# A change to a kernel

A Trainium2 kernel in raw Bass. Each change is traced through the code before it is run; then its result is given, and at the end why.

## The inputs

From the reference program:

~~~python
kernel_name = 'mk_perceiver_d1_seqx_r2_6412f3'
~~~

The reference program's inputs, by name, type and shape:

~~~text
x: float32 [1, 512, 1024]
ctx_512: float32 [1, 8192, 256]
L0_xattn_Wq: float32 [1024, 1024]
L0_xattn_Wkv_expand: float32 [2048, 256]
L0_xattn_Wout: float32 [1024, 1024]
L0_attn_w_gate: float32 [5632, 1024]
L0_attn_norm_gate: float32 [1024]
L0_attn_w_down: float32 [1024, 2816]
L0_attn_norm_down: float32 [2816]
L0_ffn_rms_weight: float32 [1024]
L0_ffn_router_w: float32 [1024, 8]
L0_ffn_w_gate: float32 [8, 1024, 512]
L0_ffn_w_up: float32 [8, 1024, 512]
L0_ffn_w_down: float32 [8, 512, 1024]
L0_ffn_sw_gate: float32 [1024, 512]
L0_ffn_sw_up: float32 [1024, 512]
L0_ffn_sw_down: float32 [512, 1024]
~~~

## The kernel

This version passes the check below. Parts that the changes do not touch are left out, as marked.

~~~python
from contextlib import ExitStack
import concourse.bass as bass
from concourse import mybir
P = 128
TOK, DM, LAT = 512, 1024, 256
NT = TOK // P
KD = DM // P
KL = LAT // P
NH, HD = 16, 64
NPAIR = NH // 2
FB, KB = 2816, 22
GC, GW = 11, 256
NE, FE, KE = 8, 512, 4
NGRP = NE + 1
RAW = 2048
NABS = 2 * GC + GC
NS = 3
MAXT = NS + (2 * TOK // P + NE - 1)
XT_TILES = MAXT + 2
HEAD = ((0, 0), (0, 1), (0, 2), (1, 0), (1, 1), (1, 2), (0, 3), (1, 3))
BLK0 = NS - 1
GATHER = (XT_TILES - BLK0) * P
# ... lines 23 to 28 left out
ZB = (0, 1, 4, 3)
NZERO = 2
WQA = 6
# ... lines 32 to 37 stand in the diff
RSQRT0 = 1597463007
HBLK = [(3, 0), (2, 512), (0, 896), (1, 1024)]
SOFF = dict(HBLK)
# ... lines 41 to 45 left out
i16, i32, u32 = mybir.dt.int16, mybir.dt.int32, mybir.dt.uint32
ALU, ACT, AX = mybir.AluOpType, mybir.ActivationFunctionType, mybir.AxisListType
def program(nc, x, ctxT, wv, wqk, wo, wbit, n_gate, n_down, n_rms, wrt, wmoe, out, rows_dram):
    es = ExitStack()
    with es:
# ... lines 51 to 55 left out
        class Region:
            def __init__(self, at):
                self.at = at
            def __call__(self, name, shape, dt):
                n = 2 if dt in (bf16, i16) else 4
                for s in shape[1:]:
                    n *= s
                t = nc.alloc_sbuf_tensor_at(name, shape, dt, offset=self.at)
# ... lines 64 to 82 left out
        RT = keep("RT", [P, 512], f32)
# ... lines 84 to 95 left out
        SW = RT[:, 28:30]
# ... lines 97 to 128 left out
        RA = [a(f"RA{j}", [P, RAW], f32) for j in range(5)]
        CTX = nc.alloc_sbuf_tensor_at("CTX", [P, KL, TOK], f32, offset=V.manual_sbuf_range[0])
        WVH = nc.alloc_sbuf_tensor_at("WVH", [P, KL, DM], f32r, offset=OTH.manual_sbuf_range[0])
        WVL = nc.alloc_sbuf_tensor_at("WVL", [P, KL, DM], f32r, offset=OTL.manual_sbuf_range[0])
        XN = [nc.alloc_sbuf_tensor_at(f"XN{t}", [P, DM], f32, offset=T.manual_sbuf_range[0])
              for t, T in enumerate((PR[0], PR[1], QH, KH))]
        w = [Region(T.manual_sbuf_range[0]) for T in (XTH, XTL, V, CTH, WQH)]
# ... lines 136 to 138 left out
        ZERO = last("ZERO", [P, DM // 2], f32)
        RX = [nc.alloc_sbuf_tensor_at(f"RX{j}", [P, RAW], f32, offset=T[0].manual_sbuf_range[0])
              for j, T in enumerate((PTH, PTL))]
        def at(name, shape, dt, offset):
            return Region(start + offset)(name, shape, dt)
        b = Region(start)
# ... lines 145 to 150 stand in the diff
        TG = [b(f"TG{s}", [P, KD, 2 * GW], bf16) for s in range(2)]
        z = Region(b.at)
        TD2 = b("TD2", [P, KB - 16, DM], bf16)
        HQT = [b(f"HQT{s}", [P, KB, P], bf16) for s in range(2)]
        ND = b("ND", [P, FB], f32)
        XQ = b("XQ", [P, KD, TOK], bf16)
        RD = b("RD", [P, RAW], f32)
        SG = [b(f"SG{t}", [P, GW], f32) for t in range(2)]
        assert b.at == RA[1].manual_sbuf_range[0]
        b.at = a.at
        SG += [b(f"SG{t}", [P, GW], f32) for t in (2, 3)]
# ... lines 162 to 164 left out
        JUNK = at("JUNK", [P, RAW], bf16, 83968)
        RB = RA[1:]
        c = Region(start)
        WH, WL = [None] * 3, [None] * 3
        WH[1:] = [c(f"WH{m}", [P, RAW * 2], f32r) for m in (1, 2)]
# ... lines 170 to 172 left out
        assert c.at == HB.manual_sbuf_range[0]
        WH[0] = c("WH0", [P, RAW * 2], f32r)
        WL[0] = c("WL0", [P, RAW * 2], f32r)
# ... lines 176 to 178 left out
        assert c.at == TG[0].manual_sbuf_range[0]
        WL[1:] = [c(f"WL{m}", [P, RAW * 2], f32r) for m in (1, 2)]
        YS = c("YS", [P, DM], f32)
        RC = RB + [c(f"RC{j}", [P, RAW], f32) for j in (4, 5)]
        H3 = c("H3", [P, NT, DM], f32)
        assert c.at == RA[1].manual_sbuf_range[0]
        HE = Region(a.at)("HE", [P, FE], f32)
# ... lines 186 to 192 stand in the diff
        H3T += [nc.alloc_sbuf_tensor_at(f"H3T{t}", [P, KD, P], f32, offset=T.manual_sbuf_range[0])
                for t, T in ((2, XG), (3, HTH))]
        g = Region(RC[0].manual_sbuf_range[0])
# ... lines 196 to 200 left out
        bank = [BK[i // 3][:, i % 3 * 512:i % 3 * 512 + 512] if i < 6 else BK[i - 4][:, :] for i in range(8)]
        S = {}
        def s(name):
            if name not in S:
                S[name] = sem(name)
            return S[name]
        for n in ("const", "v_eps", "sqrt", "ln",
                  "x_in0", "x_in1", "x_in2", "x_in3", "ctx_in", "norm_in",
                  "xn", "xt_pe", "xt_hi", "xt_lo", "ct_hi", "ct_lo", "wv_hi", "wv_lo", "v_pe", "v_ev", "wv_in",
                  "wq_hi", "wq_a", "q_pe", "k_pe", "q_hi", "q_lo", "k_hi", "k_lo", "vp_hi", "vp_lo", "s_pe",
                  "nmax", "exp", "rsum", "pn", "t_pe", "pt_hi", "pt_lo", "av_pe", "ot_hi", "ot_lo",
                  "nd_in", "nr_in", "gscale", "raw_d", "rnd_d", "rnd_o", "ternd", "hst", "hmx", "wo_hi", "wo_d", "wo_p", "x2",
                  "y_tile", "hnd", "wsum", "wsum_pe", "wscale", "zq", "zt_pe", "xq",
                  "rnd", "tern_a", "tern", "g_pe", "silu", "h", "hq", "ht_pe", "hqt", "d_pe", "x3", "sh_last",
                  "h3", "h3t_pe", "h3t_a", "h3t_d", "lg_pe", "lgs", "lgt_pe", "pos_rd", "top", "e1", "pos_pe", "cnt", "slots", "scat", "zero_in", "zero",
                  "dself",
                  "slots_m", "rows", "y_all", "m_hi", "e_in", "et_pe", "et_hi", "et_lo", "gate_pe", "up_pe", "esilu", "eh", "ht2_pe",
                  "ht_hi", "ht_lo", "y2_pe", "ys_a", "ys_d", "y_st", "fin_in0", "fin_in1", "fin_in2", "fin_in3", "fin", "out"):
# ... lines 219 to 223 left out
        in_b = [sem(f"raw_b{j}") for j in range(4)]
# ... lines 225 to 229 left out
        def three(e, dst, pairs, first, last):
            m, n = None, len(pairs)
            for i, (sh, sl, mh, ml) in enumerate(pairs):
                for j, (st, mv) in enumerate(((sh, mh), (sh, ml), (sl, mh))):
                    m = e.matmul(dst, st, mv, start=first and i == 0 and j == 0, stop=last and i == n - 1 and j == 2)
            return m
        def highs(e, dst, pairs, first=True):
            for i, (sh, mh, ml) in enumerate(pairs):
                e.matmul(dst, sh, mh, start=first and i == 0, stop=False)
                e.matmul(dst, sh, ml, start=False, stop=False)
        def lows(e, dst, pairs):
            for i, (sl, mh) in enumerate(pairs):
                m = e.matmul(dst, sl, mh, start=False, stop=i == len(pairs) - 1)
# ... lines 243 to 251 left out
        def col(k):
            return SM[:, 4 * k:4 * k + 4]
        def inv_sqrt(e, v, q, dst, sync_value):
# ... lines 255 to 257 left out
            o(e.reciprocal(dst, q))
            o(e.tensor_tensor(t, dst, dst, ALU.mult))
            o(e.tensor_tensor(t, t, v, ALU.mult))
            o(e.tensor_scalar(t, t, -0.5, 1.5, ALU.mult, ALU.add))
# ... lines 262 to 276 left out
        def layer_norm_stats(e):
# ... lines 278 to 290 left out
            e.scalar_tensor_tensor(out=col(1), in0=MV[:, :, 0:1].rearrange("p a b -> p (a b)"), scalar=-1.0,
                                   in1=col(0), op0=ALU.mult, op1=ALU.mult).then_inc(s("ln"), 1)
# ... lines 293 to 303 left out
        def _(e):
# ... lines 305 to 338 left out
            with e.Fori(5, NPAIR - 1) as c:
# ... lines 340 to 351 left out
            e.wait_ge(s("wo_d"), 1)
            sum_load(4, 3, None)
            e.wait_ge(s("wo_p"), 1)
            sum_load(3, 2, None)
            e.wait_ge(s("wo_p"), 2)
# ... lines 357 to 359 left out
            def bit_load(j, chunk, name, uses):
                e.wait_ge(s(name), uses)
                e.dma_start(RB[j][:, :], wbit[chunk]).then_inc(in_b[j], 16)
            def down_load(i, odd, waits):
                if waits is not None:
                    e.wait_ge(s("ternd"), waits)
                src = wbit[2 * GC + i] if isinstance(i, int) else \
# ... lines 367 to 402 stand in the diff
                        e.wait_ge(free_c[j], gi)
                    e.dma_start(RC[j][:, :], wmoe[bass.ds(gi * 6 + j, 1), :, :].rearrange("a p n -> p (a n)"))\
# ... lines 405 to 407 left out
            e.sem_inc(s("e_in"), 16 * NS)
            e.wait_ge(s("rows"), 1)
            e.dma_start(XG[:, :], rows_dram[P:2 * P, :]).then_inc(s("e_in"), 16)
            total = e.value_load(CNT[0:1, 31:32], min_val=NS + NE, max_val=MAXT)
            for i in range(NT - NS):
                row = e.snap((total - BLK0 + i) * P)
                e.dma_start(rows_dram[bass.ds(row, P), :], H3[:, NS + i, :]).then_inc(s("sh_rows"), 16)
            e.wait_ge(s("sh_rows"), 16 * (NT - NS))
            e.wait_ge(s("et_pe"), 2 * NS + 2)
            e.dma_start(XG[:, :], rows_dram[2 * P:3 * P, :]).then_inc(s("e_in"), 16)
            e.sem_inc(s("y_st"), 16 * (NS + 1))
            def tile(t):
                row, row2 = e.snap((t - NS) * P), e.snap((t - NS + 3) * P)
# ... lines 421 to 424 left out
            with e.Fori(1, NE) as gi:
                group_loads(gi + 1, False)
                n, t0 = group_of(e, gi)
                with e.Fori(0, n) as i:
# ... lines 429 to 433 left out
            with e.Fori(0, n) as i:
                tile(t0 + i)
            row = e.snap((total - NS) * P)
# ... lines 437 to 449 left out
        def _(e):
# ... lines 451 to 461 left out
            e.affine_select(out=TRI[:, :], in_=TRI[:, :], compare_op=ALU.is_gt, fill=0.0, base=0,
                            pattern=[[1, P]], channel_multiplier=-1).then_inc(s("const"), 1)
# ... lines 464 to 470 stand in the diff
            def w_split(c, first, second=False):
                for q, at in enumerate((slice(0, WQA * P), slice(WQA * P, STRIP))):
# ... lines 473 to 479 left out
                    e.tensor_tensor(hi.rearrange("p (a b) -> p a b", b=P), RA[0][:, at].rearrange("p (a b) -> p a b", b=P),
                                    ONEF[:, :].rearrange("p (a b) -> p a b", a=1).to_broadcast([P, (WQA, STRIP // P - WQA)[q], P]),
                                    ALU.mult).then_inc(s("wq_hi"), 1)
# ... lines 483 to 494 left out
            with e.Fori(2, NPAIR) as c:
                w_split(c, False)
                v_lo(c - 1)
            def wo_lo(m):
                e.wait_ge(s("wo_hi"), WO_ORDER.index(m) + 1)
                e.tensor_tensor(WOL[m][:, :, :], r3(RA[WO_SLOTS[m]][:, :], 2), WOH[m][:, :, :].bitcast(f32),
                                ALU.subtract).then_inc(s("wo_p"), 1)
            wo_lo(1)
# ... lines 503 to 511 stand in the diff
                e.tensor_tensor(HB[:, t, cs], HB[:, t, cs], ND[:, cs], ALU.mult).then_inc(s("hnd"), 1)
            e.wait_ge(s("nd_in"), 16)
            for t in range(NT):
                norm_down(t, t, 0, 2 * GW)
            with e.Fori(1, 4) as it:
                for t in range(NT):
                    norm_down(t, it * 4 + t, it * (2 * GW), 2 * GW)
            for t in range(NT):
# ... lines 520 to 525 stand in the diff
            for k in range(2):
                for t in range(NT):
# ... lines 528 to 534 left out
            for t in range(NT):
                for k, dst in enumerate((GA, GB)):
                    e.indirect_dma_start(dst[:, t, :], None, rows_dram[0:GATHER, :],
# ... lines 538 to 540 left out
        def _(e):
# ... lines 542 to 553 left out
            for t in range(NT):
                e.tensor_scalar(XN[t][:, :], XRES[:, t, :], col(0)[:, t:t + 1], col(1)[:, t:t + 1], ALU.mult, ALU.add)\
# ... lines 556 to 573 left out
            def q_split(c):
                e.wait_ge(s("q_hi"), c + 1)
                e.scalar_tensor_tensor(out=QL[:, :], in0=bank[6], scalar=HD ** -0.5, in1=QH[:, :].bitcast(f32),
                                       op0=ALU.mult, op1=ALU.subtract).then_inc(s("q_lo"), 1)
# ... lines 578 to 606 left out
            def wo_lo(m):
                e.wait_ge(s("wo_hi"), WO_ORDER.index(m) + 1)
                e.tensor_tensor(WOL[m][:, :, :], r3(RA[WO_SLOTS[m]][:, :], 2), WOH[m][:, :, :].bitcast(f32),
                                ALU.subtract).then_inc(s("wo_d"), 1)
# ... lines 611 to 635 left out
            def weight_scales():
                e.wait_ge(s("wsum_pe"), 1)
                o(e.tensor_scalar(MC[:, 0:1], bank[7][:, 0:1], 1.0 / (2 * FB * DM), 1e-5, ALU.mult, ALU.max))
                o(e.tensor_scalar(MC[:, 1:2], bank[7][:, 1:2], 1.0 / (FB * DM), 1e-5, ALU.mult, ALU.max))
                e.reciprocal(SW[:, :], MC[:, :]).then_inc(s("wscale"), 1)
            def gate_rows(t):
# ... lines 642 to 646 left out
                ins.then_inc(s("x2"), 1)
                e.wait_ge(s("x2"), t + 1)
# ... lines 649 to 652 left out
                o(e.scalar_tensor_tensor(out=zt[:, :], in0=XRES[:, t, :], scalar=col(1)[:, one], in1=NG[:, :],
                                         op0=ALU.add, op1=ALU.mult))
                o(e.tensor_reduce(col(6)[:, one], zt[:, :], AX.X, ALU.max, apply_absolute_value=True))
                inv_sqrt(e, col(2)[:, one], col(3)[:, one], col(5)[:, one], veps[0])
                o(e.tensor_scalar(col(7)[:, one], col(6)[:, one], col(5)[:, one], 1e-5, ALU.mult, ALU.max))
                o(e.reciprocal(col(8)[:, one], col(7)[:, one]))
                o(e.tensor_scalar(col(8)[:, one], col(8)[:, one], col(5)[:, one], 127.0, ALU.mult, ALU.mult))
                if t >= 2:
                    e.wait_ge(s("zt_pe"), t - 1)
                o(e.tensor_scalar(ZQ[t % 2][:, :].bitcast(i16), zt[:, :], col(8)[:, one], None, ALU.mult))
                e.tensor_copy(ZQ[t % 2][:, :], ZQ[t % 2][:, :].bitcast(i16)).then_inc(s("zq"), 1)
            def gate_scale(ts):
                e.tensor_scalar(col(9)[:, ts], col(7)[:, ts], MC[:, 0:1], 1.0 / 127.0, ALU.mult, ALU.mult)\
                    .then_inc(s("gscale"), 1)
# ... lines 667 to 670 left out
            e.tensor_reduce(WS[:, 0:1], ACCW[:, 0:2 * GC], AX.X, ALU.add)
            e.tensor_reduce(WS[:, 1:2], ACCW[:, 2 * GC:NABS], AX.X, ALU.add).then_inc(s("wsum"), 1)
            e.wait_ge(s("norm_in"), 32)
            weight_scales()
            gate_rows(0)
# ... lines 676 to 702 stand in the diff
                e.bn_stats(BH[:, t, bass.ds(u, 1), :].rearrange("p a b -> p (a b)"), HB[:, t, bass.ds(at, width)])\
                    .then_inc(s("hst"), 1)
            def unit_max(u, at, width):
                waits(e, ("hnd", u * 4 + 4))
# ... lines 707 to 760 stand in the diff
                e.wait_ge(s("hnd"), 20 + n + 1)
                e.tensor_reduce(AMAX[:, c - 4, t:t + 1], HB[:, t, c * GW:c * GW + GW], AX.X, ALU.max,
                                apply_absolute_value=True).then_inc(s("hmx"), 1)
            def hidden_scale(t0, n):
                two = slice(t0, t0 + n)
                e.wait_ge(s("hst"), 20 + 2 * (t0 + n))
                e.wait_ge(s("hmx"), 5 + 2 * (t0 + n))
# ... lines 768 to 774 left out
                o(e.tensor_tensor(x, mean, mean, ALU.mult))
                o(e.scalar_tensor_tensor(out=x, in0=var, scalar=1e-8, in1=x, op0=ALU.add, op1=ALU.add))
                o(e.tensor_scalar(SEED[:, two], x.bitcast(i32), 1, None, ALU.logical_shift_right))
                o(e.tensor_scalar(y.bitcast(i32), SEED[:, two], -1.0, float(RSQRT0), ALU.mult, ALU.add))
                for _ in range(3):
                    o(e.tensor_tensor(a, y, y, ALU.mult))
                    o(e.scalar_tensor_tensor(out=b, in0=a, scalar=-0.5, in1=x, op0=ALU.mult, op1=ALU.mult))
                    o(e.scalar_tensor_tensor(out=y, in0=b, scalar=1.5, in1=y, op0=ALU.add, op1=ALU.mult))
                o(e.tensor_tensor(col(13)[:, two], col(11)[:, two], y, ALU.mult))
                o(e.tensor_scalar(col(13)[:, two], col(13)[:, two], 1e-5, None, ALU.max))
                o(e.reciprocal(col(6)[:, two], col(13)[:, two]))
                e.tensor_scalar(col(8)[:, two], col(13)[:, two], MC[:, 1:2], 1.0 / 127.0, ALU.mult, ALU.mult)
                o(e.scalar_tensor_tensor(out=col(6)[:, two], in0=col(6)[:, two], scalar=127.0, in1=y, op0=ALU.mult,
                                         op1=ALU.mult))
            def hidden_integers(t):
                if t:
                    e.wait_ge(s("ht_pe"), 3 * t)
                for k0, k1 in HGRP if t == 0 else ((0, KB),):
                    at = slice(k0 * P, k1 * P)
                    o(e.tensor_scalar(HQ[:, at].bitcast(i16), HB[:, t, at], col(6)[:, t:t + 1], None, ALU.mult))
                    e.tensor_copy(HQ[:, at], HQ[:, at].bitcast(i16)).then_inc(s("hq"), 1)
            def second_residual(t):
                for q in range(2):
                    v = XRES[:, t, q * 512:q * 512 + 512]
                    e.wait_ge(s("d_pe"), 2 * t + q + 1)
                    ins = e.scalar_tensor_tensor(out=v, in0=bank[2 * (t % 2) + q], scalar=col(8)[:, t:t + 1], in1=v,
                                                 op0=ALU.mult, op1=ALU.add)
                ins.then_inc(s("x3"), 1)
# ... lines 803 to 814 left out
            def hidden(t):
                waits(e, ("esilu", t + 1), ("up_pe", t + 1))
                for q in range(2):
                    cs = slice(q * 256, q * 256 + 256)
                    e.tensor_tensor(HE[:, cs], bank[1][:, cs], SI[:, cs], ALU.mult).then_inc(s("eh"), 1)
# ... lines 820 to 844 left out
            def router_rows(t):
                one = slice(t, t + 1)
                tile_stats(e, t, 1e-6)
                e.sem_inc(s("v_eps"), 1)
                veps[0] += 1
                o(e.scalar_tensor_tensor(out=H3[:, t, :], in0=XRES[:, t, :], scalar=col(1)[:, one], in1=NR[:, :],
                                         op0=ALU.add, op1=ALU.mult))
                inv_sqrt(e, col(2)[:, one], col(3)[:, one], col(5)[:, one], veps[0])
                e.sem_inc(s("ln"), 1)
# ... lines 854 to 859 stand in the diff
            last_block(3)
            last_maximum(2)
# ... lines 862 to 872 stand in the diff
            hidden_integers(2)
            second_residual(0)
            hidden_integers(3)
            e.wait_ge(s("x3"), 1)
            e.wait_ge(s("nr_in"), 16)
            router_rows(0)
            for t in range(1, NT):
# ... lines 880 to 882 left out
                e.wait_ge(s("x3"), t + 1)
                router_rows(t)
# ... lines 885 to 889 left out
            router_evac(3)
            e.wait_ge(s("lg_pe"), 2)
# ... lines 892 to 897 stand in the diff
            o(e.tensor_copy(LG[:, :, :], bank[7][:, 0:32].rearrange("p (a b) -> p a b", a=NT)))
            for t in range(NT):
# ... lines 900 to 915 left out
            o(e.memset(CTF[:, 0:1], float(NS)))
            o(e.memset(CTF[:, 11:12], float(NS)))
# ... lines 918 to 926 left out
            for t in range(NT):
                ins = e.scalar_tensor_tensor(out=AT[:, t, :], in0=CTF[:, 11:19], scalar=float(P),
                                             in1=POS[:, 8 * t:8 * t + 8], op0=ALU.mult, op1=ALU.add)
            o(ins)
            for k in range(2):
                ins = e.tensor_tensor(SLM[:, k, :, :], AT[:, :, :], M0B[:, k, :, :], ALU.mult)
# ... lines 933 to 940 left out
            o(e.tensor_tensor(WT[:, 1, :], WT[:, 1, :], WT[:, 0, :], ALU.mult))
            for t in range(1, NS):
# ... lines 943 to 970 left out
            def routed(t, cs):
# ... lines 972 to 975 left out
                e.scalar_tensor_tensor(out=v, in0=GB[:, t, cs], scalar=WT[:, 1, t:t + 1], in1=v,
                                       op0=ALU.mult, op1=ALU.add).then_inc(s("fin"), 1)
# ... lines 978 to 984 left out
        def _(e):
            e.preload_act_table(ACT.Sqrt)
            e.wait_ge(s("ctx_in"), 16)
            e.activation(CTH[:, :, :], CTX[:, :, :], ACT.Copy).then_inc(s("ct_hi"), 1)
            for k in range(KL):
                e.wait_ge((s("wv_in"), in_a[0])[k], 16)
                e.activation(WVH[:, k, :], RA[0][:, k * DM:k * DM + DM], ACT.Copy).then_inc(s("wv_hi"), 1)
            def v_evac(n):
                t, q = divmod(n, 2)
                e.wait_ge(s("v_pe"), n + 1)
                e.activation(V[:, t, q * 512:q * 512 + 512], bank[VB[n % 4]], ACT.Copy).then_inc(s("v_ev"), 1)
# ... lines 996 to 1021 left out
            def k_split(c):
                e.wait_ge(s("k_pe"), c + 1)
                e.activation(KH[:, :], bank[7], ACT.Copy).then_inc(s("k_hi"), 1)
            def q_split(c):
                e.wait_ge(s("q_pe"), c + 1)
                e.activation(QH[:, :], bank[6], ACT.Copy, scale=HD ** -0.5).then_inc(s("q_hi"), 1)
            def values_hi(c):
                e.activation(VH[:, :, 0:3:2, :], V[:, :, bass.ds(c * P, P)].rearrange("p t (a b) -> p t a b", a=2),
                             ACT.Copy).then_inc(s("vp_hi"), 1)
# ... lines 1031 to 1038 left out
            def probs_hi(c):
                for h in range(2):
                    e.wait_ge(s("t_pe"), c * 2 + h + 1)
                    e.activation(PTH[h][:, :], STR[h][:, 0:STRIP], ACT.Copy).then_inc(s("pt_hi"), 1)
# ... lines 1043 to 1055 left out
            def wo_hi(m):
                j = WO_SLOTS[m]
                e.wait_ge(in_a[j], 16 * WO_IN[m])
                e.activation(WOH[m][:, :, :], r3(RA[j][:, :], 2), ACT.Copy).then_inc(s("wo_hi"), 1)
            def pair(c, more):
# ... lines 1061 to 1072 left out
                else:
                    wo_hi(0)
                    wo_hi(1)
# ... lines 1076 to 1079 left out
            with e.Fori(5, NPAIR - 1) as c:
# ... lines 1081 to 1083 left out
            wo_hi(3)
            probs_hi(NPAIR - 1)
            e.wait_ge(s("vp_lo"), NPAIR)
            wo_hi(2)
# ... lines 1088 to 1091 left out
            def rows_out(t):
                e.wait_ge(s("zt_pe"), t + 1)
                e.activation(XQ[:, :, t * P:t * P + P], r3(bank[ZB[t]].bitcast(bf16), 8), ACT.Copy)\
                    .then_inc(s("xq"), 1)
            def rounded(j, use):
# ... lines 1097 to 1108 stand in the diff
                e.wait_ge(s("rnd"), 2 * c + q + 1)
                e.activation(TX[c - 2][:, 4 * q:4 * q + 4, :].rearrange("p a b -> p (a b)"), RB16[j], ACT.Sign)\
                    .then_inc(s("tern_a"), 1)
            rounded(0, 0)
            root(e, col(2)[:, 0:1], col(3)[:, 0:1])
            for j in range(1, 4):
                rounded(j, 0)
            rows_out(0)
            root(e, col(2)[:, 1:2], col(3)[:, 1:2])
            rounded(0, 1)
            rounded(1, 1)
            rows_out(1)
            root(e, col(2)[:, 2:3], col(3)[:, 2:3])
            rounded(2, 1)
            rounded(3, 1)
            rows_out(2)
            e.wait_ge(s("y_tile"), NT)
            sign(2, 0)
            root(e, col(2)[:, 3:4], col(3)[:, 3:4])
# ... lines 1128 to 1135 stand in the diff
                    e.wait_ge(s("gscale"), 2)
                elif n == 0:
                    e.wait_ge(s("gscale"), 1)
                e.wait_ge(s("g_pe"), n + 2)
                if c:
# ... lines 1141 to 1188 stand in the diff
                    e.activation(HQT[t % 2][:, k0:k1, :], r3(bank[HTB[t][q]].bitcast(bf16)[:, 0:P * (k1 - k0)], k1 - k0),
                                 ACT.Copy).then_inc(s("hqt"), 1)
            def split(gi, t0, ms=(0, 1, 2), qs=(0, 1)):
                for m in ms:
                    if t0 is not None:
                        e.wait_ge(s(("gate_pe", "up_pe", "y2_pe")[m]), t0 + (m == 2))
                    for q in qs:
                        e.wait_ge(in_c[2 * m + q], gi * 16 + 16)
                        e.activation(WH[m][:, q * RAW:q * RAW + RAW], RC[2 * m + q][:, :], ACT.Copy)\
                            .then_inc(s("m_hi"), 1)
            def router_root(t):
                root(e, col(2)[:, t:t + 1], col(3)[:, t:t + 1])
            def router_scale(t):
                e.wait_ge(s("ln"), t + 2)
                e.activation(H3[:, t, :], H3[:, t, :], ACT.Copy, scale=col(5)[:, t:t + 1]).then_inc(s("h3"), 1)
            def router_rows(t):
                router_root(t)
                router_scale(t)
# ... lines 1207 to 1216 stand in the diff
            def rows_hi(t):
                for q in range(2):
                    e.wait_ge(s("et_pe"), t * 2 + q + 1)
                    e.activation(ETH[:, 4 * q:4 * q + 4, :], r3(bank[4 + q], 4), ACT.Copy).then_inc(s("et_hi"), 1)
            e.wait_ge(s("d_pe"), 2 * NT)
            split(0, None, (1,), (0,))
            rows_hi(0)
            for q in range(2):
                e.activation(H3T[0][:, 4 * q:4 * q + 4, :], r3(bank[HB3[0][q]], 4), ACT.Copy).then_inc(s("h3t_a"), 1)
            router_root(3)
            router_evac(1)
            split(0, None, (1,), (1,))
            router_scale(3)
# ... lines 1230 to 1233 left out
            def result(t):
                waits(e, ("y2_pe", t + 1), ("y_st", t * 16 + 16))
                e.activation(YS[:, 0:512], bank[2], ACT.Copy).then_inc(s("ys_a"), 1)
            def hidden(t, more=True):
                e.wait_ge(s("gate_pe"), t + 1)
                e.activation(SI[:, :], bank[0], ACT.Silu).then_inc(s("esilu"), 1)
                for q in range(2):
                    e.wait_ge(s("ht2_pe"), t * 2 + q + 1)
                    e.activation(HTH[:, 2 * q:2 * q + 2, :], r3(bank[6 + q][:, 0:256], 2), ACT.Copy)\
# ... lines 1243 to 1251 left out
            for t in range(1, NS):
                hidden(t)
            e.sem_inc(s("ys_a"), NS)
            split(1, NS)
            e.wait_ge(s("ys_d"), NS)
            e.wait_ge(s("cnt"), 1)
            with e.Fori(1, NE) as gi:
                n, t0 = group_of(e, gi)
                with e.Fori(0, n) as i:
# ... lines 1261 to 1271 left out
        def _(e):
# ... lines 1273 to 1378 left out
            e.wait_ge(s("wo_d"), 1)
            wout(0, 0, (0, 1), True, False)
            e.wait_ge(s("wo_p"), 1)
# ... lines 1382 to 1385 left out
            e.wait_ge(s("wo_d"), 2)
            wout(0, 1, (4, 5), False, False)
            wout(0, 0, (4, 5), False, False)
            e.wait_ge(s("wo_p"), 2)
# ... lines 1390 to 1402 left out
            def gate_block(weights, out, t):
                for k in range(KD):
                    m = e.matmul(bank[out], XQ[:, k, t * P:t * P + P], weights[:, k, :],
                                 start=k == 0, stop=k == KD - 1)
                m.then_inc(s("g_pe"), 1)
            def gate_group(c, p, weights, name, n):
                e.wait_ge(s(name), n)
                for t in range(NT):
# ... lines 1411 to 1435 stand in the diff
                    if t == 0 and q:
                        e.wait_ge(s("hq"), q + 1)
                    if HTW[t][q] is not None:
                        e.wait_ge(s("hqt"), HTW[t][q])
                    if t == 2 and q == 2:
                        e.wait_ge(s("h"), 8 + 36 + 5)
                    for k in range(k0, k1):
# ... lines 1443 to 1467 stand in the diff
                    e.wait_ge(s("x3"), t + 2)
                elif t == 3:
# ... lines 1470 to 1498 left out
            def rows_t(t, q, rows):
                if q == 0 and rows is None:
                    e.wait_ge(s("e_in"), t * 16 + 16)
                for k in range(4):
                    cs = slice((4 * q + k) * P, (4 * q + k + 1) * P)
                    m = e.transpose(bank[4 + q][:, k * P:k * P + P], XG[:, cs] if rows is None else rows[:, cs],
                                    IDF[:, :])
                m.then_inc(s("et_pe"), 1)
            def routing(step):
                if step == (0, 0):
                    logits(0)
                elif step == (0, 1):
# ... lines 1511 to 1619 left out
~~~

## The check

Each version is built for the chip and then run in the instruction-level simulator with its race detector on. The run must end, and the outputs must be finite and agree with the reference within bounds. A version can fail by a data race, a semaphore race, a deadlock, NaN or inf, wrong values, a read of memory that it has not written, or a refusal by the build. The simulator fills memory that was never written with NaN and refuses most reads of bytes that still belong to an earlier tile.

## Change 1, to the kernel above

~~~diff
--- before.py
+++ after.py
@@ -32,6 +32,7 @@
 HGRP = ((0, 8), (8, 16), (16, 22))
 WO_ORDER = (0, 1, 3, 2)
 TAIL = ((9, 0), (9, 1), (10, 0), (10, 1), (9, 2), (9, 3), (10, 2), (10, 3))
+DORD = (0, 1, 2, 3, 8, 9, 6, 7, 10)
 HTB = ((4, 5, 4), (4, 5, 4), (4, 5, 6), (4, 5, 6))
 HTW = ((None, None, 1), (3, None, 4), (6, 5, None), (7, 8, 9))
 MAGIC = 12582912.0
@@ -145,6 +146,8 @@
         TD1 = b("TD1", [P, 16, DM], bf16)
         TX = [nc.alloc_sbuf_tensor_at(f"TX{c}", [P, KD, 2 * GW], bf16, offset=T.manual_sbuf_range[0])
               for c, T in ((2, WOL[1]), (3, WOH[1]))]
+        def gate_buffer(c):
+            return TG[c % 4] if c % 4 < 2 else TX[c % 4 - 2]
         HQ = b("HQ", [P, FB], bf16)
         b.at = start + 38912
         HB = b("HB", [P, NT, FB], f32)
@@ -186,7 +189,7 @@
         RB16 = [RB[j][:, :].bitcast(i16)[:, 0:RAW] for j in range(4)]
         RD2 = nc.alloc_sbuf_tensor_at("RD2", [P, RAW], f32, offset=HQT[0].manual_sbuf_range[0])
         RD16 = RD2[:, :].bitcast(i16)[:, 0:RAW]
-        SGB = nc.alloc_sbuf_tensor_at("SGB", [P, NT, GW], f32, offset=RD.manual_sbuf_range[0])
+        RD16A = RD[:, :].bitcast(i16)[:, 0:RAW]
         r = Region(TG[0].manual_sbuf_range[0])
         NR = r("NR", [P, DM], f32)
         H3T = [r(f"H3T{t}", [P, KD, P], f32) for t in range(2)]
@@ -367,36 +370,38 @@
                     wbit[bass.ds(i + 2 * GC, 1), :, :].rearrange("a p n -> p (a n)")
                 e.dma_start((RD, RD2)[odd][:, :], src).then_inc(s(("raw_d", "raw_e")[odd]), 16)
             e.wait_ge(s("wo_d"), 2)
-            down_load(0, 0, None)
             for n in range(4):
                 bit_load(n, 4 + n, "tern", 1 + n)
+            down_load(0, 0, None)
             e.wait_ge(s("y_tile"), NT)
             e.dma_start(ND[:, :], n_down.partition_broadcast(P)).then_inc(s("nd_in"), 16)
-            for n in range(2):
+            for n in range(4):
                 bit_load(n, 8 + n, "tern_a", 1 + n)
             e.wait_ge(s("zq"), NT)
             down_load(1, 1, None)
-            for n in range(2):
-                bit_load(2 + n, 10 + n, "tern_a", 3 + n)
             for n in range(4):
                 bit_load(n, 12 + n, "tern", 5 + n)
-            for i in range(2, 6):
-                down_load(i, i % 2, i - 1)
-            for n in range(4):
+            for n in range(2):
                 bit_load(n, 16 + n, "tern", 9 + n)
-                if n % 2:
-                    down_load(6 + n // 2, n // 2, 5 + n // 2)
+            down_load(2, 0, 1)
+            for n in range(2, 4):
+                bit_load(n, 16 + n, "tern", 9 + n)
+            down_load(3, 1, 2)
             for n in range(2):
                 bit_load(n, 20 + n, "tern", 13 + n)
-            down_load(8, 0, 7)
+            down_load(8, 0, 3)
             for n in range(2):
-                bit_load(2 + n, 2 * GC + 9 + n, "tern", 15 + n)
+                bit_load(2 + n, 2 * GC + 6 + n, "tern", 15 + n)
+            down_load(9, 1, 4)
+            for n in range(2):
+                bit_load(n, 2 * GC + 4 + n, "tern", 17 + n)
+            down_load(10, 0, 5)
             e.wait_ge(s("h"), 8 + 4 * GC)
             e.dma_start(NR[:, :], n_rms.partition_broadcast(P)).then_inc(s("nr_in"), 16)
             def group_loads(gi, first):
                 for j in range(6):
                     if first and j < 4:
-                        e.wait_ge(*((s("tern"), 17 + j) if j < 2 else (s("ternd"), 8 + j)))
+                        e.wait_ge(*((s("tern_a"), 5 + j) if j < 2 else (s("ternd"), DORD.index(4 + j) + 1)))
                     elif first:
                         e.wait_ge(s("d_pe"), 2 * NT)
                     else:
@@ -464,7 +469,6 @@
             e.tensor_copy(IOTA8[:, :], I8[:, 0, :]).then_inc(s("const"), 1)
             for T in (VH, VL):
                 e.memset(T[:, :, 1, :].bitcast(f32), 0.0).then_inc(s("const"), 1)
-            e.memset(ZERO[:, :], 0.0).then_inc(s("zero_in"), 1)
             def zero_rows(half):
                 src = rows_dram[bass.ds(half * (P // 2) + P * (NS - BLK0), P // 2), :]
                 e.dma_start(src.rearrange("a (u v) -> (a u) v", u=2), ZERO[:, :]).then_inc(s("zero"), 16)
@@ -503,9 +507,6 @@
             e.wait_ge(s("pn"), 2 * NPAIR)
             v_lo(NPAIR - 1)
             wo_lo(3)
-            e.wait_ge(s("zero_in"), 1)
-            for half in range(2 * (XT_TILES - NS)):
-                zero_rows(half)
             def norm_down(t, n, at, width):
                 e.wait_ge(s("hst"), n + 1)
                 cs = bass.ds(at, width)
@@ -520,6 +521,10 @@
                 norm_down(t, 16 + t, 8 * GW, GW)
             for n, (c, t) in enumerate(TAIL):
                 norm_down(t, 20 + n, c * GW, GW)
+            e.memset(ZERO[:, :], 0.0).then_inc(s("zero_in"), 1)
+            e.wait_ge(s("zero_in"), 1)
+            for half in range(2 * (XT_TILES - NS)):
+                zero_rows(half)
             e.wait_ge(s("slots"), 1)
             e.wait_ge(s("h3"), NT)
             e.wait_ge(s("zero"), 32 * (XT_TILES - NS))
@@ -676,27 +681,23 @@
             def ternary(dst, j, n):
                 e.wait_ge(s("rnd"), n + 1)
                 e.tensor_scalar(dst, RB16[j], 1.0, -1.0, ALU.min, ALU.max).then_inc(s("tern"), 1)
-            def gate_weights(p, j0, n):
+            def gate_weights(c):
+                dst = gate_buffer(c)
                 for q in range(2):
-                    ternary(TG[p][:, 4 * q:4 * q + 4, :].rearrange("p a b -> p (a b)"), j0 + q, n + q)
+                    ternary(dst[:, 4 * q:4 * q + 4, :].rearrange("p a b -> p (a b)"), 2 * (c % 2) + q, 2 * c + q)
             def down_rows(i):
                 T, k = (TD2, 2 * i - 16) if isinstance(i, int) and i >= 8 else (TD1, 2 * i)
                 return T[:, bass.ds(k, 2), :].rearrange("p a b -> p (a b)")
-            def down_own(i, n):
+            def down_clamp(i, raw):
                 at = down_rows(i)
-                e.wait_ge(s("raw_d"), n * 16 + 16)
-                e.tensor_scalar(at.bitcast(i16), RD[:, :], SW[:, 1:2], None, ALU.mult).then_inc(s("rnd_o"), 1)
-                e.wait_ge(s("rnd_o"), n + 1)
-                e.tensor_scalar(at, at.bitcast(i16), 1.0, -1.0, ALU.min, ALU.max).then_inc(s("ternd"), 1)
-            def down_clamp(i, n, raw=RD16):
-                at = down_rows(i)
-                e.wait_ge(s("rnd_d"), n + 1)
+                n = DORD.index(i)
+                e.wait_ge(s("rnd_d"), n + (1 if n < 6 else 3))
                 e.tensor_scalar(at, raw, 1.0, -1.0, ALU.min, ALU.max).then_inc(s("ternd"), 1)
-            def hidden_block(c, t, n, bank_, gate=None):
+            def hidden_block(c, t, n, bank_):
                 at = bass.ds(c * GW, GW)
                 e.wait_ge(s("silu"), n + 1)
                 e.scalar_tensor_tensor(out=HB[:, t, at], in0=bank_[:, GW:2 * GW],
-                                       scalar=col(9)[:, t:t + 1], in1=SG[t][:, :] if gate is None else gate,
+                                       scalar=col(9)[:, t:t + 1], in1=SG[t][:, :],
                                        op0=ALU.mult, op1=ALU.mult).then_inc(s("h"), 1)
             def block_stats(u, t, n, at, width):
                 waits(e, ("h", n + 9))
@@ -707,54 +708,53 @@
                 e.tensor_reduce(AMAX[:, bass.ds(u, 1), :].rearrange("p a b -> p (a b)"),
                                 HB[:, :, bass.ds(at, width)], AX.X, ALU.max, apply_absolute_value=True)\
                     .then_inc(s("hmx"), 1)
-            def first_half(it):
+            def group(c):
                 for t in range(NT):
-                    hidden_block(it * 2, t, it * 8 + t, bank[t])
-            def second_half(it):
-                for t in range(NT):
-                    hidden_block(it * 2 + 1, t, it * 8 + 4 + t, bank[4 + t])
-                    block_stats(it, t, it * 8 + 4 + t, it * (2 * GW), 2 * GW)
-            def two_groups(it):
-                first_half(it)
-                gate_weights(0, 0, it * 4 + 4)
-                unit_max(it - 1, (it - 1) * (2 * GW), 2 * GW)
-                down_own(it * 2, it)
-                second_half(it)
-                gate_weights(1, 2, it * 4 + 6)
-                down_clamp(it * 2 + 1, it)
-            gate_weights(0, 0, 0)
+                    hidden_block(c, t, 4 * c + t, bank[4 * (c % 2) + t])
+                    if c % 2:
+                        block_stats(c // 2, t, 4 * c + t, (c - 1) * GW, 2 * GW)
+            def pair_max(u):
+                unit_max(u, u * (2 * GW), 2 * GW)
+            gate_weights(0)
             gate_rows(1)
-            gate_weights(1, 2, 2)
+            gate_weights(1)
             gate_rows(2)
             gate_scale(slice(0, 3))
             gate_rows(3)
             gate_scale(slice(3, 4))
             for n, (c, t) in enumerate(HEAD):
-                if n == 7:
-                    gate_weights(0, 0, 8)
                 hidden_block(c, t, n, bank[4 * c + t])
                 if c:
                     block_stats(0, t, n, 0, 2 * GW)
-            gate_weights(1, 2, 10)
-            down_own(0, 0)
-            down_clamp(1, 0)
-            first_half(1)
-            unit_max(0, 0, 2 * GW)
-            down_own(2, 1)
-            second_half(1)
-            down_clamp(3, 1)
-            with e.Fori(2, 4) as it:
-                two_groups(it)
+            gate_weights(4)
+            group(2)
+            gate_weights(5)
+            pair_max(0)
+            group(3)
+            gate_weights(6)
+            group(4)
+            gate_weights(7)
+            down_clamp(0, RD16A)
+            pair_max(1)
+            group(5)
+            gate_weights(8)
+            down_clamp(1, RD16)
+            group(6)
+            gate_weights(9)
+            down_clamp(2, RD16A)
+            pair_max(2)
+            group(7)
+            gate_weights(10)
+            down_clamp(3, RD16)
             for t in range(NT):
                 hidden_block(8, t, 32 + t, bank[t])
-                if t == NT - 1:
-                    gate_weights(0, 0, 20)
                 block_stats(4, t, 32 + t, 8 * GW, GW)
-            unit_max(3, 6 * GW, 2 * GW)
-            down_own(8, 4)
+                if t == 1:
+                    pair_max(3)
+            down_clamp(8, RD16A)
             def last_block(n):
                 c, t = TAIL[n]
-                hidden_block(c, t, 36 + n, bank[4 * (10 - c) + t], (SG[t][:, :], SGB[:, t, :])[c - 9])
+                hidden_block(c, t, 36 + n, bank[4 * (10 - c) + t])
                 block_stats(c - 4, t, 36 + n, c * GW, GW)
             def last_maximum(n):
                 c, t = TAIL[n]
@@ -854,6 +854,7 @@
             last_block(0)
             last_block(1)
             unit_max(4, 8 * GW, GW)
+            down_clamp(9, RD16)
             last_block(2)
             last_maximum(0)
             last_maximum(1)
@@ -862,11 +863,12 @@
             last_maximum(3)
             hidden_scale(0, 2)
             hidden_integers(0)
-            down_clamp(9, 4, RB16[2])
-            down_clamp(10, 5, RB16[3])
             hidden_integers(1)
             for n in range(4, 8):
                 last_block(n)
+            down_clamp(6, RB16[2])
+            down_clamp(7, RB16[3])
+            down_clamp(10, RD16A)
             for n in range(4, 8):
                 last_maximum(n)
             hidden_scale(2, 2)
@@ -892,6 +894,7 @@
             split(0, 1, (1,))
             split(0, 2, (0,))
             e.wait_ge(s("lg_pe"), NT)
+            e.wait_ge(s("zero"), 32 * (XT_TILES - NS))
             e.tensor_copy(HE[0:8, :], bank[7][0:8, :]).then_inc(s("lgs"), 1)
             split(0, 2, (1,))
             e.wait_ge(s("lgt_pe"), 1)
@@ -1097,12 +1100,13 @@
                 if not isinstance(use, int) or use:
                     e.wait_ge(in_b[j], use * 16)
                 e.activation(RB16[j], RB[j][:, :], ACT.Copy, scale=SW[:, 0:1]).then_inc(s("rnd"), 1)
-            def rounded_down(n):
-                e.wait_ge(s("raw_e"), n * 16 + 16)
-                e.activation(RD16, RD2[:, :], ACT.Copy, scale=SW[:, 1:2]).then_inc(s("rnd_d"), 1)
-            def rounded_last(j):
-                e.wait_ge(in_b[j], 5 * 16)
-                e.activation(RB16[j], RB[j][:, :], ACT.Copy, scale=SW[:, 1:2]).then_inc(s("rnd_d"), 1)
+            def rounded_down(raw, arrived, n):
+                e.wait_ge(arrived, n * 16)
+                e.activation(raw.bitcast(i16)[:, 0:RAW], raw, ACT.Copy, scale=SW[:, 1:2]).then_inc(s("rnd_d"), 1)
+            def sign_down(i, j, n):
+                e.wait_ge(s("rnd_d"), n)
+                e.activation(TD1[:, 2 * i:2 * i + 2, :].rearrange("p a b -> p (a b)"), RB16[j], ACT.Sign)\
+                    .then_inc(s("tern_a"), 1)
             e.wait_ge(s("wscale"), 1)
             def sign(c, j):
                 q = j % 2
@@ -1128,8 +1132,8 @@
             sign(2, 1)
             sign(3, 2)
             sign(3, 3)
-            e.wait_ge(s("zero"), 32 * (XT_TILES - NS))
             e.preload_act_table(ACT.Silu)
+            rows_out(3)
             def head_block(n):
                 c, t = HEAD[n]
                 if t == 3:
@@ -1141,48 +1145,57 @@
                     e.wait_ge(s("h"), 9 + HEAD.index((0, t)))
                 e.activation(SG[t][:, :], bank[4 * c + t][:, 0:GW], ACT.Silu, scale=col(9)[:, t:t + 1])\
                     .then_inc(s("silu"), 1)
-            for n in range(3):
-                head_block(n)
-            rows_out(3)
-            for n in range(3, 6):
+            for n in range(7):
                 head_block(n)
             rounded(0, 2)
+            head_block(7)
             rounded(1, 2)
-            for n in range(6, 8):
-                head_block(n)
-            rounded(2, 2)
-            rounded(3, 2)
-            rounded_down(0)
-            def gate_block(n, t, bank_):
+            def gate_block(c, t):
+                n = 4 * c + t
                 waits(e, ("g_pe", n + 2), ("h", n + 5))
-                e.activation(SG[t][:, :], bank_[:, 0:GW], ACT.Silu, scale=col(9)[:, t:t + 1]).then_inc(s("silu"), 1)
-            def gate_group(c, p):
-                for t in range(NT):
-                    gate_block(4 * c + t, t, bank[4 * p + t])
-            gate_group(2, 0)
-            rounded_down(1)
-            gate_group(3, 1)
-            with e.Fori(2, 4) as it:
-                for j in (0, 1):
-                    rounded(j, it + 1)
-                gate_group(it * 2, 0)
-                for j in (2, 3):
-                    rounded(j, it + 1)
-                rounded_down(it)
-                gate_group(it * 2 + 1, 1)
-            for j in (0, 1):
-                rounded(j, 5)
-            gate_group(8, 0)
-            e.wait_ge(s("ternd"), 9)
+                e.activation(SG[t][:, :], bank[4 * (c % 2) + t][:, 0:GW], ACT.Silu, scale=col(9)[:, t:t + 1])\
+                    .then_inc(s("silu"), 1)
+            def group(c):
+                j, use = 2 * ((c + 3) % 2), (c + 3) // 2
+                gate_block(c, 0)
+                gate_block(c, 1)
+                rounded(j, use)
+                gate_block(c, 2)
+                gate_block(c, 3)
+                rounded(j + 1, use)
+            group(2)
+            group(3)
+            rounded_down(RD[:, :], s("raw_d"), 1)
+            group(4)
+            rounded_down(RD2[:, :], s("raw_e"), 1)
+            group(5)
+            rounded_down(RD[:, :], s("raw_d"), 2)
+            group(6)
+            rounded_down(RD2[:, :], s("raw_e"), 2)
+            group(7)
+            rounded_down(RD[:, :], s("raw_d"), 3)
+            gate_block(8, 0)
+            gate_block(8, 1)
+            rounded_down(RD2[:, :], s("raw_e"), 3)
+            gate_block(8, 2)
+            gate_block(8, 3)
+            rounded_down(RB[0][:, :], in_b[0], 6)
             for n, (c, t) in enumerate(TAIL):
-                if n == 4:
-                    rounded_last(2)
-                    rounded_last(3)
                 e.wait_ge(s("g_pe"), 36 + n + 2)
                 if c == 9:
                     e.wait_ge(s("h"), 8 + 32 + t + 1)
-                e.activation((SG[t][:, :], SGB[:, t, :])[c - 9], bank[4 * (10 - c) + t][:, 0:GW], ACT.Silu,
-                             scale=col(9)[:, t:t + 1]).then_inc(s("silu"), 1)
+                else:
+                    e.wait_ge(s("h"), 8 + 36 + TAIL.index((9, t)) + 1)
+                e.activation(SG[t][:, :], bank[4 * (10 - c) + t][:, 0:GW], ACT.Silu, scale=col(9)[:, t:t + 1])\
+                    .then_inc(s("silu"), 1)
+                if n == 1:
+                    rounded_down(RB[1][:, :], in_b[1], 6)
+                elif n == 3:
+                    sign_down(4, 0, 7)
+                elif n == 4:
+                    rounded_down(RB[2][:, :], in_b[2], 5)
+                elif n == 6:
+                    rounded_down(RB[3][:, :], in_b[3], 5)
             def hidden_t(t):
                 for q, (k0, k1) in enumerate(HGRP):
                     e.wait_ge(s("ht_pe"), 3 * t + q + 1)
@@ -1207,10 +1220,14 @@
             def router_evac(t):
                 e.wait_ge(s("h3t_pe"), 2 * t - 1)
                 e.activation(H3T[t][:, 0:4, :], r3(bank[HB3[t][0]], 4), ACT.Copy).then_inc(s("h3t_a"), 1)
-            for t in range(3):
-                hidden_t(t)
-            router_rows(0)
+            hidden_t(0)
+            rounded_down(RD[:, :], s("raw_d"), 4)
+            sign_down(5, 1, 8)
+            hidden_t(1)
+            hidden_t(2)
+            router_root(0)
             hidden_t(3)
+            router_scale(0)
             router_rows(1)
             split(0, None, (0,))
             router_rows(2)
@@ -1411,25 +1428,25 @@
                     e.wait_ge(s("h"), 4 * c + t + 1)
                     gate_block(weights, 4 * p + t, t)
             for n, (c, t) in enumerate(HEAD):
-                if n == 6:
+                if n == 5:
                     rows_t(3)
                 if c == 0:
                     e.wait_ge(s("xq"), t + 1)
                 if n in (0, 3):
                     e.wait_ge(s("tern"), 2 * c + 2)
                 gate_block(TG[c], 4 * c + t, t)
-            e.wait_ge(s("h"), 9 + HEAD.index((0, 3)))
             for c in (2, 3):
-                gate_group(c, c % 2, TX[c - 2], "tern_a", 2 * c - 2)
-            with e.Fori(2, 4) as it:
-                gate_group(it * 2, 0, TG[0], "tern", it * 4 - 2)
-                gate_group(it * 2 + 1, 1, TG[1], "tern", it * 4)
-            gate_group(8, 0, TG[0], "tern", 14)
+                e.wait_ge(s("tern_a"), 2 * c - 2)
+                for t in range(NT):
+                    e.wait_ge(s("h"), 9 + HEAD.index((c - 2, t)))
+                    gate_block(gate_buffer(c), 4 * (c % 2) + t, t)
+            for c in range(4, 9):
+                gate_group(c, c % 2, gate_buffer(c), "tern", 2 * c - 2)
             for n, (c, t) in enumerate(TAIL):
                 if t == 0:
                     e.wait_ge(s("tern"), 16 + 2 * (c - 9))
                 e.wait_ge(s("h"), 37 + t if c == 9 else 41 + t)
-                gate_block(TG[10 - c], 4 * (10 - c) + t, t)
+                gate_block(gate_buffer(c), 4 * (10 - c) + t, t)
             def hidden_t(t):
                 e.wait_ge(s("hq"), t + 3 if t else 1)
                 for q, (k0, k1) in enumerate(HGRP):
@@ -1443,25 +1460,41 @@
                         m = e.transpose(bank[HTB[t][q]].bitcast(bf16)[:, (k - k0) * P:(k - k0 + 1) * P],
                                         HQ[:, k * P:k * P + P], IDB[:, :])
                     m.then_inc(s("ht_pe"), 1)
+            def down_part(t, q, k0, k1):
+                for k in range(k0, k1):
+                    m = e.matmul(bank[2 * (t % 2) + q], HQT[t % 2][:, k, :],
+                                 (TD1[:, k, :] if k < 16 else TD2[:, k - 16, :])[:, q * 512:q * 512 + 512],
+                                 start=k == 0, stop=k == KB - 1)
+                return m
+            def down_group(t, g):
+                e.wait_ge(s("hqt"), 3 * t + g + 1)
+                k0, k1 = HGRP[g]
+                for q in range(2):
+                    m = down_part(t, q, k0, k1)
+                    if g == 2:
+                        m.then_inc(s("d_pe"), 1)
             hidden_t(0)
-            for t in range(NT):
-                if t:
-                    e.wait_ge(s("hqt"), 3 * t + 3)
-                    e.wait_ge(*((s("x3"), t - 1) if t >= 2 else (s("h"), 8 + 44)))
+            e.wait_ge(s("h"), 8 + 36 + 4)
+            e.wait_ge(s("ternd"), 4)
+            down_group(0, 0)
+            hidden_t(1)
+            e.wait_ge(s("h"), 8 + 44)
+            down_group(1, 0)
+            e.wait_ge(s("tern_a"), 6)
+            e.wait_ge(s("ternd"), 8)
+            down_group(0, 1)
+            down_group(1, 1)
+            e.wait_ge(s("ternd"), 9)
+            down_group(0, 2)
+            hidden_t(2)
+            down_group(1, 2)
+            for t in (2, 3):
+                e.wait_ge(s("hqt"), 3 * t + 3)
+                e.wait_ge(s("x3"), t - 1)
                 for q in range(2):
-                    if t == 0 and q == 1:
-                        e.wait_ge(s("h"), 8 + 36 + 4)
-                    for k in range(KB):
-                        if t == 0 and q == 0 and k % 8 == 0:
-                            e.wait_ge(s("hqt"), k // 8 + 1)
-                        if t == 0 and q == 0 and k % 2 == 0:
-                            e.wait_ge(s("ternd"), k // 2 + 1)
-                        m = e.matmul(bank[2 * (t % 2) + q], HQT[t % 2][:, k, :],
-                                     (TD1[:, k, :] if k < 16 else TD2[:, k - 16, :])[:, q * 512:q * 512 + 512],
-                                     start=k == 0, stop=k == KB - 1)
-                    m.then_inc(s("d_pe"), 1)
-                    if q == 0 and t + 1 < NT:
-                        hidden_t(t + 1)
+                    down_part(t, q, 0, KB).then_inc(s("d_pe"), 1)
+                    if t == 2 and q == 0:
+                        hidden_t(3)
             def router_t(t):
                 e.wait_ge(s("h3"), t + 1)
                 if t in (1, 2):
~~~

### Trace

1. The hunks in order.
- `DORD` gives a clamp order for the down weights.
- `gate_buffer` rotates gate weights over TG[0], TG[1], TX[0], TX[1].
- SGB is removed. RD16A views RD as int16.
- The SP load order changes: `in_b`, `raw_d`, `raw_e`, and waits on `tern`, `tern_a`, `ternd`.
- The GpSimd ZERO memset and `zero_rows` move behind `norm_down`.
- The DVE sequence is unrolled. `down_own` goes, `last_block` always uses SG[t], and the clamps of 6, 7 and 10 follow `last_block(7)`.
- A `zero` wait joins the `lgs` copy.
- ACT gets a rewritten `rounded_down` and gains `sign_down`. It loses its `zero` and `ternd` 9 waits. `rows_out(3)` moves up, and TAIL blocks of c=10 gain a wait on `h`.
- PE moves `rows_t(3)` to n == 5, changes the gate waits and splits the down matmuls.

2. Do the RB loads match their uses? in_b[0] receives chunks 4, 8, 12, 16, 20 and 2*GC+4, reaching 16 to 96. ACT's `group(c)` rounds j = 2*((c+3)%2) at use (c+3)//2. Group 2 gives j=2, use 2 (chunk 10), group 5 gives j=0, use 4 (chunk 16), and group 7 gives j=0, use 5 (chunk 20). `rounded_down(RB[0]..., 6)` needs 96, and `rounded_down(RB[2]..., 5)` needs 80, which is chunk 2*GC+6. All agree. The overwrites by `bit_load` wait for `tern` 1+n, `tern_a` 1+n, and `tern` 5+n, 9+n, 13+n, 15+n and 17+n, each being the clamp or Sign that read that buffer. Closed.

3. Do RD and RD2 carry the right down rows? RD carries 0, 2, 8, 10 (raw_d 16, 32, 48, 64). RD2 carries 1, 3, 9. `rnd_d` goes 1..6 for 0, 1, 2, 3, 8, 9, then 7, 8 for rows 4, 5 (RB[0], RB[1]), 9, 10 for rows 6, 7, and 11 for row 10. `down_clamp` waits n+1 below index 6 and n+3 above: 6→9, 7→10, 10→11. The reloads wait `ternd` 1 to 5, each the clamp that frees the buffer. Group loads use `tern_a` 5, 6 and `ternd` 7, 8, which match. Closed.

4. Can `gate_weights(c)` overwrite a buffer PE still reads? `gate_weights(6)` writes TX[0] after DVE `group(3)`, and group 2's results were already consumed. `gate_weights(10)` writes TX[0] after `group(7)`, past group 6. PE waits `tern` 2c-2: 6 for c=4, 14 for c=8, then 16 and 18 in TAIL. DVE's order 0, 1, 4, 5, ... produces those counts. Closed.

5. Does moving `rows_out(3)` ahead of `head_block(0)` stall the head? It needs the fourth `zt_pe`, from PE `rows_t(3)` at n == 5. PE first runs blocks (0,0), (0,1), (0,2), (1,0), (1,1), whose printed waits are `xq` up to 3 and `tern` 4. None needs a SiLU result. No cycle appears in the printed lines.

6. Are the SG and bank waits right for a middle trip? For (2,0), n=8, ACT waits h 13, and SG[0]'s last reader (1,0), HEAD index 3, gives h 12. For (2,3) ACT waits 16, given by index 7. PE's c=2, t=3 waits `9 + HEAD.index((0, 3))` = 15, which frees bank 3. Fine.

7. TAIL on ACT follows. Formerly c=10 wrote SGB and had no `h` wait. Now it writes SG[t] under `e.wait_ge(s("h"), 8 + 36 + TAIL.index((9, t)) + 1)`. TAIL is (9,0), (9,1), (10,0), (10,1), (9,2), (9,3), (10,2), (10,3).
- n=2: h 45, from `last_block(0)`.
- n=3: h 46, from `last_block(1)`.
- n=6, (10,2): index of (9,2) is 4, so h 49.
- n=7: h 50.
Since `block_stats` waits `("h", n + 9)` for its own block n, block 36+4 = 40 is the one that brings h to 49, namely `last_block(4)`.

8. Can DVE reach `last_block(4)` while ACT stands at n=6? The DVE order is `last_block(3)`, the maxima, `hidden_scale(0, 2)`, `hidden_integers(0)`, `hidden_integers(1)`, then `for n in range(4, 8): last_block(n)`. `hidden_integers(1)` begins with `e.wait_ge(s("ht_pe"), 3 * t)`, so `ht_pe` must reach 3. Its first two increments come from PE `hidden_t(0)`, q=0 and q=1, and the third from q=2.

9. Can PE give the third? `hidden_t(0)` at q=2 runs `e.wait_ge(s("hqt"), HTW[t][q])` with HTW[0][2] = 1, because HTB[0] = (4, 5, 4) reuses bank 4. The first `hqt` comes from ACT `hidden_t(0)`, q=0. Could its count have a head start? PE waits `hqt` 3t+g+1 for group g of tile t, and ACT waits `ht_pe` 3t+q+1, so neither count has an offset.

10. Where does ACT call `hidden_t(0)`? After the whole TAIL loop. The new text places only `rounded_down` and `sign_down` inside that loop. The chain is therefore: ACT n=6 waits h 49. DVE's `last_block(4)` is behind `hidden_integers(1)`, which waits `ht_pe` 3. PE q=2 waits `hqt` 1. ACT's `hidden_t(0)` is behind n=6. The Trainium skill's TensorE page says only LDWEIGHTS may be pulled ahead while matmuls keep program order, and its PSUM page calls the ScalarE and VectorE queues strict FIFO, so nothing slips past these waits. In the old code n=6 and n=7 needed only `g_pe` and ACT reached `hidden_t(0)` freely.

11. Could an earlier wait hide this? In SP and ACT, `rounded_down(RD2, raw_e, 3)` needs `ternd` 4, from `down_clamp(3)` before DVE's group 8. `sign_down(4, 0, 7)` needs ACT's own seventh `rnd_d`. `rounded_down(RB[2]..., 5)` follows `tern` 15. All are met, so the engines do reach step 10.

12. Remaining places, briefly. RD2 overlaps HQT[0] and part of HQT[1]; `down_clamp(9)` precedes `hidden_integers(0)` on DVE, whose `hq` leads through PE to ACT's HQT write. RD under H3 is last read by `down_clamp(10)`, ahead of DVE's `router_rows`. ZERO's placement is left out, so its late memset cannot be judged, but it does not bear on the cycle.

13. Weighing: loads, counts and buffer rotation agree. The SGB removal creates a four-link wait cycle ACT, DVE, PE, ACT, with values 49, 3 and 1, independent of timing. It is met on every schedule before any output is finished. The forecast is a deadlock.

Verdict before the run: it deadlocks (chance of passing: 3 in 100).

### Result

The version deadlocked.

~~~text
DeadlockException: Deadlock detected!
simulate(): machine quiescent with 36 timeline(s) still parked — deadlock:
  core 0 I-1546: parked on SemWait { wait: SyncWait { sync_type: semaphore, id: 170, ant_name: Some("ht_pe"), wait_mode: sem_ge_imm, wait_value: Some(3), wait_reg: None }, receive_overhead_ns: 7 }
  core 0 I-2696: parked on SemWait { wait: SyncWait { sync_type: semaphore, id: 168, ant_name: Some("h"), wait_mode: sem_ge_imm, wait_value: Some(49), wait_reg: None }, receive_overhead_ns: 8 }
[cut]
~~~

## Trying a fix

Steps 7 to 10 found this fault. The parked `h` 49 is ACT's TAIL wait at n=6, and `ht_pe` 3 is `hidden_integers(1)` on DVE, ahead of `last_block(4)`. The third link, `hqt` 1 on PE, is likely in the cut part. Issuing `last_block(4)` and `last_block(5)` earlier keeps the SG reuse.

~~~diff
--- before.py
+++ after.py
@@ -864,6 +864,8 @@
             hidden_scale(0, 2)
             hidden_integers(0)
+            for n in (4, 5):
+                last_block(n)
             hidden_integers(1)
-            for n in range(4, 8):
+            for n in (6, 7):
                 last_block(n)
             down_clamp(6, RB16[2])
~~~

`last_block(4)` and `last_block(5)` need only `silu` 41 and 42, which ACT gives at n=4 and n=5, so `h` reaches 49 and 50 before DVE waits for `ht_pe` 3. ACT then leaves TAIL and supplies `hqt` 1. Block order and all counts stay the same. The remaining risk is a fault that the deadlock hid, in the late `ZERO` memset, the reuse of TX or the split down matmuls; their printed waits agree. Chance of passing: 83 in 100.

The patched version passed the check.

The pass confirms that the cycle is gone; the patched version was not run on a chip. The patch cures the fault, leaves SGB dropped and keeps every wait. It gives up some freedom on DVE: `hidden_integers(1)` now stands behind two blocks that wait `silu` 41 and 42. `last_block(6)` and `last_block(7)` may stay behind it, since ACT's last two TAIL waits need neither. The change's other hunks were not tested one by one.

## Why change 1 failed

The deciding rule is that ACT, DVE and PE each work in program order, so a wait added on ACT must be met by DVE work that needs nothing ACT does later, not even through PE. Before the change SGB protected these lines: blocks with c=10 had a buffer of their own, so ACT left TAIL without waiting for any `last_block` of DVE; its c=9 blocks waited only for the `h` of group 8. The code's waits form the cycle in any timing, so a chip would hang too (not run).

The trace in hindsight. The forecast was right, and steps 7 to 10 decided it. Step 13 is false in its count: "a four-link wait cycle ACT, DVE, PE, ACT" has three links, one per value. Step 12 left the late ZERO memset open, since its placement is left out. The patched version keeps that memset where the change put it, so its pass settles that doubt under the simulator, and there only. The same holds for the load and clamp orders of steps 2 and 3.

To carry over. When a separate buffer is dropped and its writes gain a wait for the earlier reader, find where that reader stands in its engine's program and check that nothing up to and including it needs, directly or through another engine, later work of the waiting engine.
